# A change to a kernel

A Trainium2 kernel in Tile for eight cores. Each change is traced through the code before it is run; then its result is given, and at the end why.

## The inputs

From the reference program:

~~~python
kernel_name = 'mk_macaron_d1_jaxref_r8_72aaf0'
_drawn_inputs = setup_float32
def setup_float32(seed: int=0):
    np.random.seed(seed)
    _w = jnp.asarray
    def _L0_attn_setup():
        import jax, jax.numpy as jnp
        import numpy as np
        N_HEADS = 16
        ROPE_BASE = 10000.0
        def _rope(x):
            B, L, H, Dh = x.shape
            half = Dh // 2
            inv_freq = 1.0 / ROPE_BASE ** (jnp.arange(0, half, dtype=jnp.float32) / half)
            ang = jnp.arange(L, dtype=jnp.float32)[:, None] * inv_freq[None, :]
            cos = jnp.concatenate([jnp.cos(ang), jnp.cos(ang)], axis=-1).astype(x.dtype)
            sin = jnp.concatenate([jnp.sin(ang), jnp.sin(ang)], axis=-1).astype(x.dtype)
            cos = cos[None, :, None, :]
            sin = sin[None, :, None, :]
            x1, x2 = (x[..., :half], x[..., half:])
            rot = jnp.concatenate([-x2, x1], axis=-1)
            return x * cos + rot * sin
        key = jax.random.key(0)
        k1, k2, k3 = jax.random.split(key, 3)
        B, L, D = (2, 256, 128)
        x = jax.random.normal(k1, (B, L, D), dtype=jnp.float32)
        w_qkv = jax.random.normal(k2, (3 * D, D), dtype=jnp.float32) * D ** (-0.5)
        w_out = jax.random.normal(k3, (D, D), dtype=jnp.float32) * D ** (-0.5)
        return {'x': x, 'w_qkv': w_qkv, 'w_out': w_out}
    _L0_attn_in = _L0_attn_setup()
    def _L0_ffn_setup():
        import jax, jax.numpy as jnp
        import numpy as np
        B, S, D, E, F = (2, 256, 128, 14, 256)
        key = jax.random.key(0)
        k = jax.random.split(key, 4)
        h = jax.random.normal(k[0], (B, S, D), dtype=jnp.float32)
        router_w = jax.random.normal(k[1], (D, E), dtype=jnp.float32) * 0.02
        w1 = jax.random.uniform(k[2], (E, D, F), dtype=jnp.float32, minval=-1.0, maxval=1.0) * float(np.sqrt(6.0 / D))
        w2 = jax.random.uniform(k[3], (E, F, D), dtype=jnp.float32, minval=-1.0, maxval=1.0) * float(np.sqrt(6.0 / F))
        b1 = jnp.zeros((E, F), dtype=jnp.float32)
        b2 = jnp.zeros((E, D), dtype=jnp.float32)
        return {'h': h, 'router_w': router_w, 'w1': w1, 'b1': b1, 'w2': w2, 'b2': b2}
    _L0_ffn_in = _L0_ffn_setup()
    _d = {'L0_attn_x': _L0_attn_in['x'], 'L0_attn_w_qkv': _L0_attn_in['w_qkv'], 'L0_attn_w_out': _L0_attn_in['w_out'], 'L0_ffn_router_w': _L0_ffn_in['router_w'], 'L0_ffn_w1': _L0_ffn_in['w1'], 'L0_ffn_b1': _L0_ffn_in['b1'], 'L0_ffn_w2': _L0_ffn_in['w2'], 'L0_ffn_b2': _L0_ffn_in['b2']}
    _x0 = _d['L0_attn_x']
    _d['L0_attn_x'] = jax.random.normal(jax.random.fold_in(jax.random.key(0), 1), (4, 1024, 128), dtype=_x0.dtype)
    del _x0
    return _d
def setup_float32(seed=0):
    import zlib
    import numpy as np
    out = dict(_drawn_inputs(seed))
    spreads = {'L0_ffn_b1': (0.0, 0.711), 'L0_ffn_b2': (0.0, 0.684)}
    factors = {}
    for name, (base, spread) in spreads.items():
        noise = np.random.default_rng([zlib.crc32(name.encode()), seed]).standard_normal(out[name].shape)
        drawn = base * np.exp(spread * noise) if base else spread * noise
        out[name] = jnp.asarray(drawn.astype(out[name].dtype))
    for name, factor in factors.items():
        out[name] = (out[name] * factor).astype(out[name].dtype)
    return out
def setup_inputs():
    return {k: jnp.asarray(v).astype(jnp.bfloat16) for k, v in setup_float32(0).items()}
~~~

## The kernel

This version passes the check below.

~~~python
from contextlib import nullcontext
from functools import partial
import numpy as np
import ml_dtypes
import concourse.tile as tile
from concourse import mybir
import concourse.bass as bass
from concourse.libnrt import (
    PhysicalAddress,
    get_dma_mask_from_physical,
    logical_to_physical_core_id,
)
BF = mybir.dt.bfloat16
F32 = mybir.dt.float32
U32 = mybir.dt.uint32
AF = mybir.ActivationFunctionType
OP = mybir.AluOpType
ENG = mybir.EngineType
NE = 14
SCALE = 8.0 ** -0.5
SAFE = 64.0
def input_shard_spec():
    return {"L0_attn_x": (("core_a", "core_b"), "hbm", None)}
def _tables():
    p = np.arange(128)
    d = p % 8
    inv = 1.0 / 10000.0 ** (np.arange(4, dtype=np.float32) / 4.0)
    ang = np.arange(1024, dtype=np.float32)[:, None] * inv[None, :].astype(np.float32)
    perm = (4 * np.arange(128)[None, :] + np.arange(4)[:, None]).reshape(-1)
    perm = np.concatenate([perm, 512 + perm])
    c, s = np.cos(ang)[perm], np.sin(ang)[perm]
    cos = c[:, d % 4].T
    sin = s[:, d % 4].T
    tab = np.zeros((2, 128, 1024), np.float32)
    for h in range(2):
        tab[h, :, :512] = cos[:, h * 512 : h * 512 + 512]
        tab[h, :, 512:] = sin[:, h * 512 : h * 512 + 512]
    cf = np.zeros((128, 176), np.float32)
    cf[:, :14] = np.arange(14)[None, :]
    cf[:, 160:] = p[:, None] // 8 == np.arange(16)[None, :]
    cf[:, 18:22] = -0.5
    cf[:, 22] = np.e
    cf[:, 32:160] = np.eye(128)
    cb = np.eye(128).astype(np.float32)
    sel = np.zeros((NE, NE, 128), np.float32)
    for e in range(NE):
        sel[e, e, :] = 1.0
    bf = ml_dtypes.bfloat16
    blk = p[:, None] // 8 == p[None, :] // 8
    blob = np.concatenate([cf.view(bf), cb.astype(bf), blk.astype(bf)], axis=1)
    return tab.astype(bf), blob, sel.astype(bf)
def kernel(tc, ins, outs):
    nc = tc.nc
    x_in, out = ins["L0_attn_x"], outs[0]
    tab_np, cb_np, sel_np = _tables()
    tab_d = nc.inline_tensor(tab_np, name="rope_tab")
    cb_d = nc.inline_tensor(cb_np, name="const_bf16")
    sel_d = nc.inline_tensor(sel_np, name="const_sel")
    pid = nc.sync.partition_id()
    with (
        tc.sbuf_pool(name="const", bufs=1) as cp,
        tc.sbuf_pool(name="work", bufs=2) as wp,
        tc.sbuf_pool(name="probs", bufs=8) as prp,
        tc.psum_pool(name="ps", bufs=1) as pp,
    ):
        x0 = cp.tile([128, 4, 128], BF, name="x0")
        nc.sync.dma_start(out=x0[:], in_=x_in[0].rearrange("(p t) d -> p t d", t=4))
        cblob = cp.tile([128, 608], BF, name="cblob")
        nc.scalar.dma_start(out=cblob[:], in_=cb_d[:, :])
        w1 = cp.tile([128, NE, 256], BF, name="w1")
        nc.sync.dma_start(out=w1[:], in_=ins["L0_ffn_w1"][:, :, :].rearrange("e d f -> d e f"))
        rw = cp.tile([128, NE], BF, name="rw")
        nc.scalar.dma_start(out=rw[:], in_=ins["L0_ffn_router_w"][:, :])
        sel = cp.tile([NE, NE, 128], BF, name="sel")
        nc.scalar.dma_start(out=sel[:], in_=sel_d[:, :, :])
        bias = cp.tile([NE, 384], BF, name="bias")
        wq = cp.tile([128, 4, 128], BF, name="wq")
        nc.scalar.dma_start(
            out=wq[:, :3], in_=ins["L0_attn_w_qkv"][:, :].rearrange("(c p) d -> p c d", p=128)
        )
        nc.scalar.dma_start(out=wq[:, 3], in_=ins["L0_attn_w_out"][:, :])
        w2 = cp.tile([128, NE, 2, 128], BF, name="w2")
        nc.sync.dma_start(
            out=w2[:], in_=ins["L0_ffn_w2"][:, :, :].rearrange("e (p c) d -> p e c d", c=2)
        )
        tab = cp.tile([128, 1024], BF, name="tab")
        nc.sync.dma_start(
            out=tab[:], in_=tab_d[bass.ds(pid % 2, 1), :, :].rearrange("o p f -> p (o f)")
        )
        cf = cblob[:, :352].bitcast(F32)
        ident = cblob[:, 352:480]
        blk = cblob[:, 480:]
        identf = cf[:, 32:160]
        iota = cf[:, :NE]
        neghalf = cf[:, 18:22]
        w1v = w1[:].rearrange("d e (f c) -> d e c f", c=2)
        b1v = bias[:, :256].rearrange("e (f c) -> e c f", c=2)
        b2v = bias[:, 256:]
        warm = cp.tile([128, 512], BF, name="warm")
        nc.vector.memset(warm[:], 0.0)
        def keep_warm(k, tag="acc", bufs=1):
            pz = pp.tile([128, 512], F32, tag=tag, name="pz", bufs=bufs)
            for _ in range(k):
                nc.tensor.matmul(pz[:], warm[:, :128], warm[:], start=True, stop=True)
        vaug = cp.tile([128, 8, 4, 4, 32], BF, name="vaug")
        vflat = vaug[:].rearrange("p k i (w jj) c -> p k (i w) jj c", jj=2)
        nc.gpsimd.memset(vaug[:, :4], 0.0)
        nc.vector.memset(vaug[:, 4:], 0.0)
        nc.gpsimd.dma_start(out=bias[:, :256], in_=ins["L0_ffn_b1"][:, :])
        nc.gpsimd.dma_start(out=bias[:, 256:], in_=ins["L0_ffn_b2"][:, :])
        wT = cp.tile([128, 6, 128], BF, name="wT")
        def prep_weights():
            pw = pp.tile([128, 4, 128], BF, tag="o", name="pw")
            for c in range(4):
                nc.tensor.transpose(pw[:, c], wq[:, c], ident)
            nc.scalar.copy(wT[:, :4], pw[:])
            for c in range(2):
                src = wT[:, c].rearrange("p (h t u) -> p h t u", t=2, u=4)
                dst = wT[:, 4 + c].rearrange("p (h t u) -> p h t u", t=2, u=4)
                nc.gpsimd.tensor_scalar(dst[:, :, 0], src[:, :, 1], -1.0, 1.0, op0=OP.mult, op1=OP.mult)
                nc.gpsimd.tensor_copy(dst[:, :, 1], src[:, :, 0])
        relaxed = [False]
        lastpow = [None]
        busy = set()
        def layernorm(xs, T):
            st = wp.tile([128, T, 6], F32, tag=f"st{T}", name="st")
            mv = wp.tile([128, T, 2], F32, tag=f"mv{T}", name="mv")
            for t in range(T):
                nc.vector.bn_stats(st[:, t], xs[:, t])
            for t in range(T):
                nc.vector.bn_aggr(mv[:, t], st[:, t])
            ve = wp.tile([128, T], F32, tag=f"ve{T}", name="ve")
            nc.vector.tensor_scalar(ve[:], mv[:, :, 1], 1e-5, None, op0=OP.add)
            rs = wp.tile([128, T], F32, tag=f"rs{T}", name="rs")
            lastpow[0] = nc.gpsimd.tensor_tensor(rs[:], ve[:], neghalf[:, :T], op=OP.pow)
            yield
            if relaxed[0]:
                yield
            h = wp.tile([128, T, 128], BF, tag=f"h{T}", name="h")
            for t in range(T):
                nc.vector.tensor_scalar(
                    h[:, t], xs[:, t], mv[:, t, 0:1], rs[:, t : t + 1], op0=OP.subtract, op1=OP.mult
                )
            return h
        def transposed(h, T, key):
            ps = pp.tile([128, T, 128], BF, tag="m", name="psT")
            for t in range(T):
                nc.tensor.transpose(ps[:, t], h[:, t], ident)
            hT = wp.tile([128, T * 128], BF, tag=f"hT{key}", name="hT", bufs=4)
            nc.vector.tensor_copy(hT[:], ps[:].rearrange("p t n -> p (t n)"))
            return hT
        def front(xs, T, use_act):
            n = T * 128
            h = yield from layernorm(xs, T)
            yield
            hT = transposed(h, T, f"f{T}")
            yield
            lg = pp.tile([128, T, 16], F32, tag="m", name="lg")
            for t in range(T):
                nc.tensor.matmul(lg[:, t, :NE], hT[:, t * 128 : t * 128 + 128], rw[:], start=True, stop=True)
            ls = wp.tile([128, T, NE], F32, tag=f"ls{T}", name="ls")
            mx = wp.tile([128, T, 8], F32, tag=f"mx{T}", name="mx")
            ix = wp.tile([128, T, 8], U32, tag=f"ix{T}", name="ix")
            oh = wp.tile([128, T, NE], BF, tag=f"oh{T}", name="oh")
            for t in range(T):
                nc.vector.max(mx[:, t], lg[:, t, :NE])
            for t in range(T):
                nc.vector.max_index(ix[:, t], mx[:, t], lg[:, t, :NE])
            ixf = wp.tile([128, T], F32, tag=f"ixf{T}", name="ixf")
            nc.vector.tensor_copy(ixf[:], ix[:, :, 0])
            for t in range(T):
                nc.vector.tensor_scalar(oh[:, t], iota, ixf[:, t : t + 1], None, op0=OP.is_equal)
            nc.vector.tensor_copy(ls[:], lg[:, :, :NE])
            yield
            if relaxed[0]:
                yield
            po = pp.tile([NE, n], BF, tag="m", name="po")
            for t in range(T):
                nc.tensor.transpose(po[:, t * 128 : t * 128 + 128], oh[:, t], ident)
            ohT = wp.tile([NE, n], BF, tag=f"ohT{T}", name="ohT", bufs=4)
            nc.vector.tensor_copy(ohT[:], po[:])
            yield
            sh = wp.tile([128, T, NE], F32, tag=f"sh{T}", name="sh")
            nc.gpsimd.tensor_tensor(
                sh[:], ls[:], mx[:, :, 0:1].to_broadcast([128, T, NE]), op=OP.subtract
            )
            ex = wp.tile([128, T, NE], F32, tag=f"ex{T}", name="ex", bufs=4)
            if use_act:
                nc.scalar.activation(ex[:], sh[:], AF.Exp)
            else:
                nc.gpsimd.tensor_tensor(
                    ex[:], cf[:, 22:23].unsqueeze(1).to_broadcast([128, T, NE]), sh[:], op=OP.pow
                )
            return hT[:], ohT[:], ex
        def gate(ex, T):
            sm = wp.tile([128, T], F32, tag=f"sm{T}", name="sm", bufs=4)
            nc.vector.reduce_sum(sm[:], ex[:], axis=mybir.AxisListType.X)
            gw = wp.tile([128, T], F32, tag=f"gw{T}", name="gw", bufs=4)
            nc.vector.reciprocal(gw[:], sm[:])
            nc.vector.tensor_scalar(gw[:], gw[:], 0.5, None, op0=OP.mult)
            return gw
        def masks_by_dma(M, ohT, T):
            n = T * 128
            dr = tc.dram_tile([NE, n], BF)
            nc.sync.dma_start(out=dr[:, :], in_=ohT)
            nc.sync.dma_start(out=M, in_=dr.unsqueeze(0).to_broadcast([128, NE, n]))
        def hidden(T, tag):
            busy.add(tag)
            return pp.tile([128, 2, T * 128], F32, tag=tag, name="hid")
        def masks(T):
            return wp.tile([128, NE, T * 128], BF, tag=f"M{T}", name="M")
        def moe_up(T, hT, ohT, M, hid, per, lead=2, pool=0):
            n = T * 128
            xm = wp.tile([128, NE, n], BF, tag=f"xm{T}", name="xm")
            chunks = [range(e0, min(e0 + per, NE)) for e0 in range(0, NE, per)]
            def prepare(es):
                ee = slice(es[0], es[-1] + 1)
                eng = nc.gpsimd if es[0] < pool * per else nc.vector
                eng.tensor_tensor(
                    xm[:, ee], M[:, ee], hT.unsqueeze(1).to_broadcast([128, len(es), n]), op=OP.mult
                )
            def up(es):
                for e in es:
                    for c in range(2):
                        nc.tensor.matmul(
                            hid[:, c], w1v[:, e, c], xm[:, e], start=(e == 0 and c == 0), stop=False,
                            skip_group_check=True,
                        )
            for k in range(min(lead, len(chunks))):
                prepare(chunks[k])
            for k in range(len(chunks)):
                yield 1
                if k + lead < len(chunks):
                    prepare(chunks[k + lead])
                up(chunks[k])
                if T == 1:
                    yield
            yield
            for c in range(2):
                nc.tensor.matmul(hid[:, c], b1v[:, c], ohT, start=False, stop=(c == 1), skip_group_check=True)
        def up_by_pe(T, cuts, hT, ohT, M, hid):
            n = T * 128
            xm = wp.tile([128, NE, n], BF, tag=f"xm{T}", name="xm")
            last = len(cuts) - 2
            def mask(k):
                e0, e1 = cuts[k], cuts[k + 1]
                pm = pp.tile([128, 4, n], F32, tag="S", name="pm", bufs=2)
                for e in range(e0, e1):
                    nc.tensor.matmul(pm[:, e - e0], sel[:, e], ohT, start=True, stop=True)
                nc.scalar.copy(M[:, e0:e1], pm[:, : e1 - e0])
            def mul(k):
                ee = slice(cuts[k], cuts[k + 1])
                nc.vector.tensor_tensor(
                    xm[:, ee], M[:, ee], hT.unsqueeze(1).to_broadcast([128, cuts[k + 1] - cuts[k], n]), op=OP.mult
                )
            def up(k):
                for e in range(cuts[k], cuts[k + 1]):
                    for c in range(2):
                        nc.tensor.matmul(
                            hid[:, c], w1v[:, e, c], xm[:, e], start=(e == 0 and c == 0), stop=False,
                            skip_group_check=True,
                        )
            mask(0)
            mask(1)
            yield
            mul(0)
            yield
            for k in range(last + 1):
                if k + 2 <= last:
                    mask(k + 2)
                if k == 0:
                    yield
                up(k)
                if k < last:
                    mul(k + 1)
                    yield
            for c in range(2):
                nc.tensor.matmul(hid[:, c], b1v[:, c], ohT, start=False, stop=(c == 1), skip_group_check=True)
        def up_aside(hT, ohT, M, hid):
            xm = wp.tile([128, NE, 128], BF, tag="xm1", name="xm")
            cuts = [0, 4, 8, 12, 14]
            for k in range(5):
                if k < 4:
                    e0, e1 = cuts[k], cuts[k + 1]
                    pm = pp.tile([128, 4, 128], F32, tag="m", name="pm")
                    for e in range(e0, e1):
                        nc.tensor.matmul(pm[:, e - e0], sel[:, e], ohT, start=True, stop=True)
                    nc.vector.tensor_copy(M[:, e0:e1], pm[:, : e1 - e0])
                    nc.vector.tensor_tensor(
                        xm[:, e0:e1], M[:, e0:e1], hT.unsqueeze(1).to_broadcast([128, e1 - e0, 128]), op=OP.mult
                    )
                if k > 0:
                    for e in range(cuts[k - 1], cuts[k]):
                        for c in range(2):
                            nc.tensor.matmul(
                                hid[:, c], w1v[:, e, c], xm[:, e], start=(e == 0 and c == 0), stop=False,
                                skip_group_check=True,
                            )
                if k < 4:
                    yield 1
            for c in range(2):
                nc.tensor.matmul(hid[:, c], b1v[:, c], ohT, start=False, stop=(c == 1), skip_group_check=True)
        def moe_gelu(hid, T):
            g = wp.tile([128, 2, T * 128], BF, tag=f"g{T}", name="g")
            nc.scalar.activation(g[:], hid[:], AF.Gelu)
            busy.discard("hid")
            return g
        def moe_down(xs, T, res, ohTs, exs, M, g, on_act, pool=(), tag="o", bufs=1, step=None, gws=None, after=None):
            n = T * 128
            per = T // len(ohTs)
            def bias2():
                for u, ohT in enumerate(ohTs):
                    s = slice(u * per * 128, (u + 1) * per * 128)
                    a = (ohT, b2v) if T == 1 else (b2v, ohT)
                    nc.tensor.matmul(po2[:, s], *a, start=False, stop=True, skip_group_check=True)
            def gates():
                gs = gws or [gate(ex, per) for ex in exs]
                return [gs[t // per][:, t % per : t % per + 1] for t in range(T)]
            gm = wp.tile([128, NE, 2, n], BF, tag=f"gm{T}", name="gm")
            po2 = pp.tile([128, n], F32, tag=tag, name="po2", bufs=bufs)
            busy.add("o")
            step = step or (2 if T == 2 else 4)
            chunks = [range(e0, min(e0 + step, NE)) for e0 in range(0, NE, step)]
            def masked(es):
                ee, ne = slice(es[0], es[-1] + 1), len(es)
                eng = nc.gpsimd if es[0] // step in pool else nc.vector
                eng.tensor_tensor(
                    gm[:, ee],
                    M[:, ee].unsqueeze(2).to_broadcast([128, ne, 2, n]),
                    g[:].unsqueeze(1).to_broadcast([128, ne, 2, n]),
                    op=OP.mult,
                )
            masked(chunks[0])
            with tc.issue_after(after[0].ins) if after else nullcontext():
                for k in pool:
                    masked(chunks[k])
            for k, es in enumerate(chunks):
                yield 1
                if k + 1 < len(chunks) and k + 1 not in pool:
                    masked(chunks[k + 1])
                for e in es:
                    for c in range(2):
                        first = e == 0 and c == 0
                        if T == 1:
                            nc.tensor.matmul(po2[:], gm[:, e, c], w2[:, e, c], start=first, stop=False, skip_group_check=True)
                        else:
                            nc.tensor.matmul(po2[:], w2[:, e, c], gm[:, e, c], start=first, stop=False, skip_group_check=True)
            gw = gates()
            bias2()
            if T == 1:
                nc.vector.scalar_tensor_tensor(
                    res[:, 0], po2[:], gw[0], xs[:, 0], op0=OP.mult, op1=OP.add
                )
                busy.discard("o")
                return
            yield
            oT = wp.tile([128, n], BF, tag=f"oT{T}", name="oT")
            if on_act:
                nc.scalar.copy(oT[:], po2[:])
            else:
                nc.vector.tensor_copy(oT[:], po2[:])
            busy.discard("o")
            yield
            pb = pp.tile([128, T, 128], BF, tag="m", name="pb")
            for t in range(T):
                nc.tensor.transpose(pb[:, t], oT[:, t * 128 : t * 128 + 128], ident)
            for t in range(T):
                nc.vector.scalar_tensor_tensor(
                    res[:, t], pb[:, t], gw[t], xs[:, t], op0=OP.mult, op1=OP.add
                )
        def run(g):
            while True:
                try:
                    next(g)
                except StopIteration as s:
                    return s.value
        x1 = cp.tile([128, 4, 128], F32, name="x1")
        qm = cp.tile([128, 16, 512], BF, name="qm")
        kvo = [cp.tile([128, 512], BF, name=f"kvo{g}") for g in range(2)]
        kvr = [cp.tile([128, 512], BF, name=f"kvr{g}") for g in range(2)]
        qs = {}
        def qkv(g):
            ts = slice(2 * g, 2 * g + 2)
            h2 = yield from layernorm(x1[:, ts], 2)
            yield
            hT = transposed(h2, 2, "a")
            yield
            tags = [dict(tag="S", bufs=2)] * 2 if g == 0 else [dict(tag="hid"), dict(tag="o")]
            pq = pp.tile([128, 2, 256], F32, name="pq", **tags[0])
            pr = pp.tile([128, 2, 256], F32, name="pr", **tags[1])
            for rot, t in ((4, pr), (0, pq)):
                for c in range(2):
                    nc.tensor.matmul(t[:, c], wT[:, (1 - c) + rot], hT[:], start=True, stop=True)
            pv = pp.tile([128, 2, 128], F32, tag="m", name="pv")
            for t in range(2):
                nc.tensor.matmul(pv[:, t], hT[:, t * 128 : t * 128 + 128], wT[:, 2], start=True, stop=True)
            rot = pr
            if g == 0:
                rot = wp.tile([128, 2, 256], BF, tag="rot", name="rot", bufs=1)
                nc.scalar.copy(rot[:], pr[:])
            nc.scalar.copy(kvo[g][:, 256:], pv[:].rearrange("p t d -> p (t d)"))
            yield
            s = slice(g * 256, g * 256 + 256)
            cos, sin = tab[:, s], tab[:, 512 + g * 256 : 768 + g * 256]
            a = wp.tile([128, 2, 256], BF, tag="ra", name="ra")
            b = wp.tile([128, 2, 256], BF, tag="rb", name="rb")
            nc.vector.tensor_tensor(a[:], pq[:], cos.unsqueeze(1).to_broadcast([128, 2, 256]), op=OP.mult)
            nc.vector.tensor_tensor(b[:], rot[:], sin.unsqueeze(1).to_broadcast([128, 2, 256]), op=OP.mult)
            nc.vector.tensor_tensor(kvo[g][:, :256], a[:, 0], b[:, 0], op=OP.add)
            q = wp.tile([128, 256], BF, tag="q", name="q")
            nc.vector.tensor_tensor(q[:], a[:, 1], b[:, 1], op=OP.add)
            qs[g] = q
            def separate(j):
                for h in range(j, 16, 4):
                    nc.vector.tensor_scalar(qm[:, h, s], q[:], cf[:, 160 + h : 161 + h], None, op0=OP.mult)
            separate(0)
            expand_v(kvo[g], 2 * g)
            exchange(g)
            expand_v(kvr[g], 2 * g + 1)
            for j in range(1, 4):
                yield
                separate(j)
        def expand_v(src, slot):
            v = src[:, 256:].rearrange("p (t iw jj d) -> p t iw jj d", t=2, iw=8, jj=2)
            for jj in range(2):
                nc.gpsimd.tensor_copy(
                    vflat[:, 2 * slot : 2 * slot + 2, :, jj, 16 * jj : 16 * jj + 8], v[:, :, :, jj]
                )
        def phys(logical):
            return PhysicalAddress.from_phys(logical_to_physical_core_id(logical))
        def hop(arm, rank):
            base = arm.logical - arm.logical % 8
            dst = phys(base + rank)
            return dst, get_dma_mask_from_physical(arm.pa.phys, dst.phys)
        def exchange(g):
            with tc.collective(
                replica_groups=[list(range(8))], shared_outs=[kvr[g][:]], sems=1, stream=f"x{g}"
            ) as cc:
                (rs,) = cc.sems
                for arm in tc.SwitchCoreId([ENG.Pool], n=128):
                    dst, mask = hop(arm, arm.logical % 8 ^ 1)
                    cc.remote_dma(
                        kvr[g][:], kvo[g][:], remote_sem=rs, pid=dst.pnc, routing_id=dst.rid,
                        dma_engine_mask=mask,
                    )
                    cc.wait_inc(rs, mask.bit_count(), acquire=[kvr[g][:]])
        def both(main, side):
            side = list(side)
            for _ in main:
                for g in list(side):
                    try:
                        next(g)
                    except StopIteration:
                        side.remove(g)
            return side
        def alternate(*gens):
            both(gens[0], gens[1:])
            for g in gens[1:]:
                run(g)
        class Result:
            def __init__(self, g):
                self.g, self.v = g, None
            def __iter__(self):
                self.v = yield from self.g
        def dummy(func):
            d = wp.tile([128, 1], F32, tag="dummy", name="dummy")
            nc.scalar.activation(d[:], cf[:, 22:23], func)
        order = tc.manual_schedule(engines={ENG.PE, ENG.Activation, ENG.DVE})
        order.__enter__()
        ts = [slice(0, 2), slice(2, 4)]
        dummy(AF.Gelu)
        keep_warm(9)
        fr = [Result(front(x0[:, ts[g]], 2, False)) for g in range(2)]
        f0, f1 = (iter(f) for f in fr)
        next(f0)
        next(f1)
        for jj in range(2):
            nc.vector.memset(vflat[:, :, :, jj, 16 * jj + 8 : 16 * jj + 9], 1.0)
        next(f0)
        next(f0)
        keep_warm(3)
        next(f1)
        next(f0)
        keep_warm(1)
        next(f1)
        keep_warm(2)
        next(f0)
        run(f0)
        hT0, ohT0, ex0 = fr[0].v
        M0, M1 = masks(2), masks(2)
        hid0 = hidden(2, "hid")
        keep_warm(2)
        next(f1)
        i0 = up_by_pe(2, [0, 2, 4, 8, 12, 14], hT0, ohT0, M0, hid0)
        next(i0)
        next(i0)
        keep_warm(3)
        next(f1)
        run(f1)
        masks_by_dma(M1[:], fr[1].v[1], 2)
        next(i0)
        keep_warm(1)
        run(i0)
        hT1, ohT1, ex1 = fr[1].v
        g0 = moe_gelu(hid0, 2)
        prep_weights()
        d0 = moe_down(x0[:, ts[0]], 2, x1[:, ts[0]], [ohT0], [ex0], M0, g0, True, pool=(6,))
        next(d0)
        hid1 = hidden(2, "acc")
        i1 = moe_up(2, hT1, ohT1, M1[:], hid1, 2, lead=3, pool=3)
        next(i1)
        for _ in range(8):
            next(d0)
        first = qkv(0)
        next(i1)
        run(d0)
        next(first)
        for _ in range(3):
            next(i1)
        next(first)
        run(i1)
        g1 = moe_gelu(hid1, 2)
        next(first)
        def second():
            yield from moe_down(x0[:, ts[1]], 2, x1[:, ts[1]], [ohT1], [ex1], M1, g1, False, pool=(5, 6))
            yield from qkv(1)
        sec = second()
        next(sec)
        next(first)
        dummy(AF.Exp)
        keep_warm(6)
        next(first)
        x2 = cp.tile([128, 4, 128], F32, name="x2")
        xo = cp.tile([128, 4, 128], BF, name="xo")
        kts = []
        for g in range(2):
            for src in (kvo[g], kvr[g]):
                kts += [src[:, :128], src[:, 128:256]]
        side = []
        crowded = [False]
        latest = [None]
        def attention():
            pend = []
            accs = {}
            for t0, T, keys, key_acc, off, done in phases:
                QB = T * 128
                nk = 512 // QB
                qs = slice(t0 * 128, t0 * 128 + QB)
                for k0 in range(keys[0], keys[1], nk):
                    for j in range(4):
                        pts = []
                        for ih in range(2):
                            sp = pp.tile([128, 2, nk, QB], F32, tag="S", name="sp", bufs=2)
                            for kk in range(nk):
                                for i2 in range(2):
                                    i = ih * 2 + i2
                                    r = slice(32 * i, 32 * i + 32) if crowded[0] else slice(0, 128)
                                    nc.tensor.matmul(
                                        sp[:, i2, kk], kts[k0 + kk][r], qm[r, 4 * i + j, qs],
                                        start=True, stop=True,
                                    )
                            pt = prp.tile([128, 2, nk, QB], BF, tag="pt", name="pt")
                            latest[0] = nc.scalar.activation(pt[:], sp[:], AF.Exp, scale=SCALE)
                            pts.append(pt)
                            if ih == 0:
                                yield
                        if len(pend) == 2 or not crowded[0]:
                            while pend:
                                pend.pop(0)()
                        fresh = key_acc not in accs
                        if fresh:
                            accs[key_acc] = pp.tile([128, 2, QB], F32, tag="acc", name="acc")
                        a = accs[key_acc][:, :, off : off + QB]
                        end = done if k0 + nk == keys[1] and j == 3 else None
                        pend.append(partial(weigh, a, pts, k0, j, nk, fresh, t0, T, end))
                        yield
            for p in pend:
                p()
        def weigh(acc, pts, k0, j, nk, fresh, t0, T, done):
            for kk in range(nk):
                for i in range(4):
                    r = slice(32 * i, 32 * i + 32)
                    nc.tensor.matmul(
                        acc[r, j // 2], vaug[:, k0 + kk, i, j], pts[i // 2][:, i % 2, kk],
                        start=fresh and kk == 0, stop=done is not None and kk == nk - 1,
                        skip_group_check=True,
                    )
            if done is not None:
                of = wp.tile([128, 2, T * 128], F32, tag=f"of{T}", name="of")
                nc.vector.tensor_copy(of[:], acc)
                side.append(chain(normalise(of, t0, T), done))
        def normalise(of, t0, T):
            yield
            while not settled:
                yield
            pt_ = pp.tile([128, T, 2, 128], F32, tag="m", name="ptT")
            for t in range(T):
                for w in range(2):
                    nc.tensor.transpose(pt_[:, t, w], of[:, w, t * 128 : t * 128 + 128], identf)
            rc = wp.tile([128, T, 2, 8], F32, tag=f"rc{T}", name="rc")
            nc.vector.reciprocal(rc[:], pt_[:].rearrange("p t w (h c) -> p t w h c", c=16)[:, :, :, :, 8])
            ot = wp.tile([128, T, 128], BF, tag=f"ot{T}", name="ot")
            for t in range(T):
                pt5 = pt_[:, t].rearrange("p w (i jj c) -> p w i jj c", i=4, jj=2)
                o5 = ot[:, t].rearrange("p (i w jj d) -> p i w jj d", i=4, w=2, jj=2)
                rc5 = rc[:, t].rearrange("p w (i jj) -> p w i jj", jj=2)
                for w in range(2):
                    nc.vector.tensor_tensor(
                        o5[:, :, w], pt5[:, w, :, :, :8],
                        rc5[:, w].unsqueeze(3).to_broadcast([128, 4, 2, 8]), op=OP.mult,
                    )
            yield
            pa = pp.tile([128, T, 128], BF, tag="m", name="pa")
            for t in range(T):
                nc.tensor.transpose(pa[:, t], ot[:, t], ident)
            at = wp.tile([128, T, 128], BF, tag=f"at{T}", name="at")
            nc.vector.tensor_copy(at[:], pa[:])
            yield
            pj = pp.tile([128, T, 128], F32, tag="m", name="pj")
            for t in range(T):
                nc.tensor.matmul(pj[:, t], at[:, t], wT[:, 3], start=True, stop=True)
            nc.vector.tensor_tensor(x2[:, t0 : t0 + T], pj[:], x1[:, t0 : t0 + T], op=OP.add)
            if t0 < 2:
                nc.vector.copy_predicated(x2[:, t0], unsafe[:].to_broadcast([128, 128]), x2s[:, t0])
        class Early:
            M = hid = None
            ohTs, gws = [None, None], [None, None]
            def tile(self, t):
                hT, ohT, ex = yield from front(x2[:, t : t + 1], 1, True)
                self.ohTs[t] = ohT
                if self.M is None:
                    self.M, self.hid = masks(2), hidden(2, "hid")
                s = slice(t * 128, t * 128 + 128)
                masks_by_dma(self.M[:, :, s], ohT, 1)
                for _ in range(3):
                    yield
                self.gws[t] = gate(ex, 1)
                for _ in range(4):
                    yield
                yield from moe_up(1, hT, ohT, self.M[:, :, s], self.hid[:, :, s], 4)
        bound = cp.tile([128, 6], F32, name="bound")
        unsafe = cp.tile([128, 1], U32, name="unsafe")
        x2s = cp.tile([128, 4, 128], F32, name="x2s")
        ones = cp.tile([128, 128], BF, name="ones")
        nc.gpsimd.memset(x2s[:], 0.0)
        nc.gpsimd.memset(ones[:], 1.0)
        def squares(*srcs):
            sq = wp.tile([128, 2, 256], BF, tag="sq", name="sq", bufs=3)
            for n, src in enumerate(srcs):
                nc.gpsimd.tensor_tensor(sq[:, n], src, src, op=OP.mult)
            return sq[:, : len(srcs)]
        def largest(sq, cols):
            n = sq.shape[1]
            ps = pp.tile([128, 2, 256], F32, tag="m", name="psn")
            mm = nc.tensor.matmul(
                ps[:, :n].rearrange("p n c -> p (n c)"), blk, sq.rearrange("p n c -> p (n c)"),
                start=True, stop=True,
            )
            return mm, nc.vector.reduce_max(cols, ps[:, :n], axis=mybir.AxisListType.X)
        def guard():
            while 0 not in qs:
                yield
            qk0 = squares(qs[0][:], kvo[0][:, :256])
            r0 = squares(kvr[0][:, :256])
            for _ in range(6):
                yield
            largest(qk0, bound[:, 0:2])
            yield
            largest(r0, bound[:, 2:3])
            while 1 not in qs:
                yield
            qk1 = squares(qs[1][:], kvo[1][:, :256])
            r1 = squares(kvr[1][:, :256])
            for _ in range(4):
                yield
            near = [*largest(qk1, bound[:, 3:5]), latest[0]]
            for eng, inst in zip((ENG.PE, ENG.DVE, ENG.Activation), near):
                with tc.issue_after(inst.ins):
                    tc.mark_branch_hint_location("exact", hint=0, engines=[eng])
            yield
            yield
            largest(r1, bound[:, 5:6])
            yield
            m = wp.tile([128, 2], F32, tag="m2", name="m2")
            nc.vector.tensor_tensor(m[:, 0:1], bound[:, 0:1], bound[:, 3:4], op=OP.max)
            nc.vector.tensor_tensor(m[:, 1:2], bound[:, 1:2], bound[:, 2:3], op=OP.max)
            for c in (4, 5):
                nc.vector.tensor_tensor(m[:, 1:2], m[:, 1:2], bound[:, c : c + 1], op=OP.max)
            nc.vector.tensor_tensor(m[:, 0:1], m[:, 0:1], m[:, 1:2], op=OP.mult)
            ok = wp.tile([128, 1], BF, tag="ok", name="ok")
            nc.vector.tensor_scalar(ok[:], m[:, 0:1], (SAFE / SCALE) ** 2, None, op0=OP.is_le)
            yield
            yield
            pc = pp.tile([128, 1], F32, tag="m", name="pc")
            nc.tensor.matmul(pc[:], ones[:], ok[:], start=True, stop=True)
            nc.vector.tensor_scalar(unsafe[:], pc[:], 127.5, None, op0=OP.is_lt)
            yield
            yield
            yield
            flag = nc.values_load(
                unsafe[0:1, 0:1], engines=[ENG.PE, ENG.Activation, ENG.DVE], min_val=0, max_val=1
            )
            yield
            with tc.If(flag, label="exact"):
                exact()
            settled.append(True)
        settled = []
        qmf = qm[:].rearrange("p h n -> p (h n)")
        def exact():
            sp = pp.tile([128, 4, 256], F32, tag="S", name="spx", bufs=2)
            pT = pp.tile([128, 8, 128], BF, tag="S", name="pTx", bufs=2)
            po = pp.tile([128, 64, 8], F32, tag="m", name="pox")
            pr = wp.tile([128, 8, 128], BF, tag="prx", name="prx", bufs=1)
            pc = wp.tile([128, 8, 128], BF, tag="pcx", name="pcx", bufs=1)
            vx = wp.tile([128, 8, 128], BF, tag="vx", name="vx", bufs=1)
            mx = wp.tile([128, 2], F32, tag="mxx", name="mxx", bufs=1)
            sums = wp.tile([128, 2, 64], F32, tag="sumx", name="sumx", bufs=1)
            o = wp.tile([128, 64, 8], BF, tag="ox", name="ox", bufs=1)
            at = wp.tile([128, 128], BF, tag="atx", name="atx", bufs=1)
            spf, prf = (a[:].rearrange("p n c -> p (n c)") for a in (sp, pr))
            vx4 = vx[:].rearrange("p k (a jj d) -> p k a jj d", jj=2, d=8)
            pof, of = (a[:].rearrange("p n c -> p (n c)") for a in (po, o))
            te, ve, ac = nc.tensor, nc.vector, nc.scalar
            with tc.tile_critical(sync_engine=ENG.DVE, name="exact"):
                sem = tc.alloc_semaphore("exact", fresh=True)
                done = 0
                def step(eng, base, *insts):
                    nonlocal done
                    eng.wait_ge(sem, base + done)
                    for inst in insts[:-1]:
                        inst()
                    insts[-1]().then_inc(sem, 1)
                    done += 1
                step(ve, 0, *[
                    partial(ve.tensor_copy, vx4[:, :, :, jj], vflat[:, :, :, jj, 16 * jj : 16 * jj + 8])
                    for jj in range(2)
                ])
                with nc.Fori(0, 64, 1, engines=[ENG.PE, ENG.Activation, ENG.DVE]) as i:
                    h, t = i % 16, i // 16
                    b = i * 7
                    step(te, b, *[
                        partial(
                            te.matmul, sp[:, k], qmf[:, bass.ds(h * 512 + t * 128, 128)], src[:, :256],
                            start=True, stop=True,
                        )
                        for k, src in enumerate((kvo[0], kvr[0], kvo[1], kvr[1]))
                    ])
                    step(ve, b, partial(ve.reduce_max, mx[:, 0:1], spf, axis=mybir.AxisListType.X))
                    step(ve, b, partial(ve.tensor_scalar, mx[:, 1:2], mx[:, 0:1], -SCALE, None, op0=OP.mult))
                    step(ac, b, partial(
                        ac.activation, prf, spf, AF.Exp, bias=mx[:, 1:2], scale=SCALE,
                        accum_out=sums[:, 0, bass.ds(i, 1)],
                    ))
                    step(te, b, *[partial(te.transpose, pT[:, k], pr[:, k], ident) for k in range(8)])
                    step(ve, b, partial(ve.tensor_copy, pc[:], pT[:]))
                    step(te, b, *[
                        partial(
                            te.matmul, pof[:, bass.ds(i * 8, 8)], pc[:, k], vx[:, k, bass.ds(h * 8, 8)],
                            start=k == 0, stop=k == 7,
                        )
                        for k in range(8)
                    ])
                done = 1 + 64 * 7
                step(ve, 0, partial(ve.reciprocal, sums[:, 1], sums[:, 0]))
                step(ve, 0, partial(
                    ve.tensor_tensor, o[:], po[:], sums[:, 1].unsqueeze(2).to_broadcast([128, 64, 8]), op=OP.mult
                ))
                for t in range(4):
                    step(te, 0, partial(te.transpose, pT[:, 0], of[:, t * 128 : t * 128 + 128], ident))
                    step(ve, 0, partial(ve.tensor_copy, at[:], pT[:, 0]))
                    step(te, 0, partial(te.matmul, sp[:, 0, :128], at[:], wT[:, 3], start=True, stop=True))
                    step(ve, 0, partial(ve.tensor_tensor, x2s[:, t], sp[:, 0, :128], x1[:, t], op=OP.add))
                step(ve, 0, partial(ve.tensor_copy, x1[:, 2:4], x2s[:, 2:4]))
                step(ve, 0, partial(ve.memset, qm[:, :, 256:], 0.0))
                for jj in range(2):
                    step(ve, 0, partial(ve.memset, vflat[:, :, :, jj, 16 * jj : 16 * jj + 8], 0.0))
        early = Early()
        third = {}
        def third_up():
            hT, ohT, ex = yield from front(x2[:, 2:3], 1, True)
            M = masks(1)
            hid = hidden(1, "o")
            yield from up_aside(hT, ohT, M, hid)
            third.update(hid=hid, M=M, ohT=ohT, gw=gate(ex, 1))
        def others(leftover):
            g = moe_gelu(early.hid, 2)
            yield
            yield from leftover
            g3 = moe_gelu(third["hid"], 1)
            third["down"] = moe_down(
                x2[:, 2:3], 1, xo[:, 2:3], [third["ohT"]], None, third["M"], g3, False, pool=range(1, 7), step=2,
                gws=[third["gw"]], after=lastpow,
            )
            yield from moe_down(
                x2[:, 0:2], 2, xo[:, 0:2], early.ohTs, None, early.M, g, True, pool=(12, 13), tag="acc", step=1,
                gws=early.gws,
            )
        def last():
            hT, ohT, ex = yield from front(x2[:, 3:4], 1, False)
            M, hid = masks(1), hidden(1, "hid")
            yield from up_by_pe(1, [0, 4, 8, 12, 14], hT, ohT, M, hid)
            gw = gate(ex, 1)
            g = moe_gelu(hid, 1)
            yield
            yield from moe_down(
                x2[:, 3:4], 1, xo[:, 3:4], [ohT], None, M, g, False, pool=(3,), tag="S", bufs=2, gws=[gw]
            )
        def chain(*gens):
            for g in gens:
                yield from g
        allx = [cp.tile([128, 7, 256], BF, name=f"allx{p}") for p in range(2)]
        outv = out[:, :, :].rearrange("b (h p t) d -> p (b h) (t d)", h=2, t=4)
        def gather(p):
            xof = xo[:, 2 * p : 2 * p + 2].rearrange("p t d -> p (t d)")
            cols = slice(256 * p, 256 * p + 256)
            with tc.collective(
                replica_groups=[list(range(8))], shared_outs=[allx[p][:]], sems=1, stream=f"gather{p}"
            ) as cc:
                (rs,) = cc.sems
                for arm in tc.SwitchCoreId([ENG.Pool], n=128):
                    rank = arm.logical % 8
                    if rank != 0:
                        dst, mask = hop(arm, 0)
                        cc.remote_dma(
                            allx[p][:, rank - 1], xof, remote_sem=rs, pid=dst.pnc, routing_id=dst.rid,
                            dma_engine_mask=mask,
                        )
                    else:
                        cc.wait_entry_barrier(synchronizes=[])
                        base = arm.logical
                        tot = 0
                        for r in range(1, 8):
                            tot += get_dma_mask_from_physical(phys(base + r).phys, arm.pa.phys).bit_count()
                        cc.wait_inc(rs, tot, acquire=[allx[p][:]])
            if p == 0:
                nc.gpsimd.dma_start(out=outv[:, 0, cols], in_=xof)
                nc.gpsimd.dma_start(out=outv[:, 1:8, cols], in_=allx[p][:])
            else:
                nc.sync.dma_start(out=outv[:, 0, cols], in_=xof)
                nc.sync.dma_start(out=outv[:, 1:5, cols], in_=allx[p][:, :4])
                nc.scalar.dma_start(out=outv[:, 5:8, cols], in_=allx[p][:, 4:])
        relaxed[0] = True
        def blank():
            for p in range(2):
                nc.vector.memset(allx[p][:], 0.0)
                yield
        phases = [
            (0, 2, (0, 4), "a", 0, None),
            (0, 1, (4, 8), "a", 0, early.tile(0)),
            (1, 1, (4, 8), "a", 128, early.tile(1)),
            (2, 1, (0, 8), "b", 0, third_up()),
            (3, 1, (0, 8), "c", 0, last()),
        ]
        side += [first, sec, chain(guard(), blank())]
        weight = {}
        for _ in attention():
            total = 0
            for g in list(side):
                w = weight.get(id(g), 0)
                if total + w <= 1:
                    total += w
                    try:
                        weight[id(g)] = next(g) or 0
                    except StopIteration:
                        side.remove(g)
            crowded[0] = total >= 1
        relaxed[0] = False
        end = side.pop()
        fill = others(chain(*side))
        steps = "E E E EE TE ET EET T ET E ET E ET E EE . . E T".split()
        warmth = [1, 2, 1, 1, 1, 1, 1, 1]
        for n, _ in enumerate(end):
            if n < len(warmth):
                keep_warm(warmth[n], "S", 2)
            for c in steps[n] if n < len(steps) else "E":
                if c != ".":
                    next(fill if c == "E" else third["down"], None)
        run(fill)
        run(third["down"])
        order.__exit__(None, None, None)
        gather(0)
        gather(1)
~~~

## The check

Each version is built for the chip and then run in the instruction-level simulator with its race detector on. The run must end, and the outputs must be finite and agree with the reference within bounds. A version can fail by a data race, a semaphore race, a deadlock, NaN or inf, wrong values, a read of memory that it has not written, or a refusal by the build. The simulator fills memory that was never written with NaN and refuses most reads of bytes that still belong to an earlier tile. Tile gives a tile its slot at its first write; tiles of one tag take their slots in the order in which the code first writes them, while other ready work may be reordered; a deadlock over slots is found when the kernel is built. The race detector takes semaphore waits and drains, with what follows from them, as order. Queue order serves between TensorE's matmuls and transposes, except in the row-tile case below; on another engine it does not order a compute instruction's write after an earlier compute instruction's read, whatever the distance. It also counts as data races, when nothing orders them, two engines on one PSUM bank and 32-partition quadrant, reads included; two matmuls from different row tiles of one tiling mode into one bank and quadrant; and two Pool instructions in which different Q7 cores both read or both write the same 16 partitions, the cores being counted from each operand's start partition. A wait on an engine's compute instruction covers its earlier compute instructions. Most reads of SBUF or PSUM bytes last written under another tensor's name are refused, padding included.

## Change 1, to the kernel above

~~~diff
--- before.py
+++ after.py
@@ -121,6 +121,7 @@
                 nc.gpsimd.tensor_copy(dst[:, :, 1], src[:, :, 0])
         relaxed = [False]
         lastpow = [None]
+        ended = []
         busy = set()
         def layernorm(xs, T):
             st = wp.tile([128, T, 6], F32, tag=f"st{T}", name="st")
@@ -209,7 +210,7 @@
             return pp.tile([128, 2, T * 128], F32, tag=tag, name="hid")
         def masks(T):
             return wp.tile([128, NE, T * 128], BF, tag=f"M{T}", name="M")
-        def moe_up(T, hT, ohT, M, hid, per, lead=2, pool=0):
+        def moe_up(T, hT, ohT, M, hid, per, lead=2, pool=0, late=False):
             n = T * 128
             xm = wp.tile([128, NE, n], BF, tag=f"xm{T}", name="xm")
             chunks = [range(e0, min(e0 + per, NE)) for e0 in range(0, NE, per)]
@@ -228,12 +229,14 @@
                         )
             for k in range(min(lead, len(chunks))):
                 prepare(chunks[k])
+            while late and not ended:
+                yield
             for k in range(len(chunks)):
                 yield 1
                 if k + lead < len(chunks):
                     prepare(chunks[k + lead])
                 up(chunks[k])
-                if T == 1:
+                if T == 1 and not late:
                     yield
             yield
             for c in range(2):
@@ -274,30 +277,6 @@
                 if k < last:
                     mul(k + 1)
                     yield
-            for c in range(2):
-                nc.tensor.matmul(hid[:, c], b1v[:, c], ohT, start=False, stop=(c == 1), skip_group_check=True)
-        def up_aside(hT, ohT, M, hid):
-            xm = wp.tile([128, NE, 128], BF, tag="xm1", name="xm")
-            cuts = [0, 4, 8, 12, 14]
-            for k in range(5):
-                if k < 4:
-                    e0, e1 = cuts[k], cuts[k + 1]
-                    pm = pp.tile([128, 4, 128], F32, tag="m", name="pm")
-                    for e in range(e0, e1):
-                        nc.tensor.matmul(pm[:, e - e0], sel[:, e], ohT, start=True, stop=True)
-                    nc.vector.tensor_copy(M[:, e0:e1], pm[:, : e1 - e0])
-                    nc.vector.tensor_tensor(
-                        xm[:, e0:e1], M[:, e0:e1], hT.unsqueeze(1).to_broadcast([128, e1 - e0, 128]), op=OP.mult
-                    )
-                if k > 0:
-                    for e in range(cuts[k - 1], cuts[k]):
-                        for c in range(2):
-                            nc.tensor.matmul(
-                                hid[:, c], w1v[:, e, c], xm[:, e], start=(e == 0 and c == 0), stop=False,
-                                skip_group_check=True,
-                            )
-                if k < 4:
-                    yield 1
             for c in range(2):
                 nc.tensor.matmul(hid[:, c], b1v[:, c], ohT, start=False, stop=(c == 1), skip_group_check=True)
         def moe_gelu(hid, T):
@@ -779,20 +758,24 @@
         def third_up():
             hT, ohT, ex = yield from front(x2[:, 2:3], 1, True)
             M = masks(1)
+            masks_by_dma(M[:], ohT, 1)
+            gw = gate(ex, 1)
+            for _ in range(4):
+                yield
             hid = hidden(1, "o")
-            yield from up_aside(hT, ohT, M, hid)
-            third.update(hid=hid, M=M, ohT=ohT, gw=gate(ex, 1))
-        def others(leftover):
-            g = moe_gelu(early.hid, 2)
-            yield
-            yield from leftover
-            g3 = moe_gelu(third["hid"], 1)
-            third["down"] = moe_down(
-                x2[:, 2:3], 1, xo[:, 2:3], [third["ohT"]], None, third["M"], g3, False, pool=range(1, 7), step=2,
+            third.update(hid=hid, M=M, ohT=ohT, gw=gw)
+            yield from moe_up(1, hT, ohT, M[:], hid, 4, lead=4, late=True)
+        def third_down():
+            g = moe_gelu(third["hid"], 1)
+            yield from moe_down(
+                x2[:, 2:3], 1, xo[:, 2:3], [third["ohT"]], None, third["M"], g, False, pool=range(1, 7), step=2,
                 gws=[third["gw"]], after=lastpow,
             )
+        def early_down():
+            g = moe_gelu(early.hid, 2)
+            yield
             yield from moe_down(
-                x2[:, 0:2], 2, xo[:, 0:2], early.ohTs, None, early.M, g, True, pool=(12, 13), tag="acc", step=1,
+                x2[:, 0:2], 2, xo[:, 0:2], early.ohTs, None, early.M, g, True, pool=(4, 5), tag="acc", step=1,
                 gws=early.gws,
             )
         def last():
@@ -841,9 +824,10 @@
                 nc.scalar.dma_start(out=outv[:, 5:8, cols], in_=allx[p][:, 4:])
         relaxed[0] = True
         def blank():
-            for p in range(2):
-                nc.vector.memset(allx[p][:], 0.0)
-                yield
+            with tc.issue_after(lastpow[0].ins):
+                for p in range(2):
+                    nc.gpsimd.memset(allx[p][:], 0.0)
+            yield
         phases = [
             (0, 2, (0, 4), "a", 0, None),
             (0, 1, (4, 8), "a", 0, early.tile(0)),
@@ -866,17 +850,18 @@
             crowded[0] = total >= 1
         relaxed[0] = False
         end = side.pop()
-        fill = others(chain(*side))
-        steps = "E E E EE TE ET EET T ET E ET E ET E EE . . E T".split()
-        warmth = [1, 2, 1, 1, 1, 1, 1, 1]
+        ended.append(True)
+        fill = dict(E=early_down(), T=third_down(), L=chain(*side))
+        steps = "ELL LLE LLE EET EEE ET EET T ET E ET E ET E E . . . T".split()
+        warmth = [0, 0, 1, 1, 1, 1, 1, 1]
         for n, _ in enumerate(end):
             if n < len(warmth):
                 keep_warm(warmth[n], "S", 2)
             for c in steps[n] if n < len(steps) else "E":
                 if c != ".":
-                    next(fill if c == "E" else third["down"], None)
-        run(fill)
-        run(third["down"])
+                    next(fill[c], None)
+        for g in fill.values():
+            run(g)
         order.__exit__(None, None, None)
         gather(0)
         gather(1)
~~~

### Trace

1. The diff, hunk by hunk.
 - `ended = []` is added, a Python flag.
 - `moe_up` gains `late`. It yields until `ended` is set and drops the extra `T == 1` yield when late.
 - `up_aside` goes, and with it three to four "m" PSUM tiles (`pm`) and the mask matmuls and copies for `M1`.
 - `third_up` fills its mask by `masks_by_dma`, computes `gate` early, takes `hid` on tag "o", calls `moe_up(..., 4, lead=4, late=True)`.
 - `others` splits into `third_down` and `early_down`. Pool chunks change from (12, 13) to (4, 5).
 - `blank` moves the `allx` memsets from DVE to Pool under `issue_after(lastpow[0].ins)`.
 - The tail loop has generators E, T, L and new `steps` and `warmth`, with two zero counts.

2. Will the third tile's up projection be whole before its Gelu reads it? Old code ran `yield from leftover` first; now only the step string orders L before T. Attention yields: phase 0 has 2×4×2 = 16, phases 1 and 2 have 8 each, phases 3 and 4 have 16 each, so bodies 1–16, 17–24, 25–32, 33–48, 49–64. A phase's last `weigh` runs in the next phase's first j, between its first and second yield, if `crowded` is false.

3. Is `crowded` false at body 49? Tile 0 is spawned before body 26. `settled`: `sec` sets `qs[1]` at body 14, `guard` then takes 4 yields, reaches `largest(qk1)` at 18, r1 at 20, `ok` at 21, `pc` at 23, the load at 26 and `settled.append` at 27. Tile 0's second next is body 27, after guard in `side`, so it is not delayed. Its 18th next, body 43, yields 1; totals of 1 then fall at bodies 44, 46, 48, 50. Body 49 gives 0. Tile 1, started at 34, first yields 1 at 51. So `crowded` is false at 49 and the third chain joins `side` for body 50.

4. The third chain has 15 nexts, bodies 50–64, never skipped because its weight is 0. Nexts 1–3 are `normalise`; 4 enters `layernorm`; 5 relaxed; 6 `h`; 7 `transposed`; 8 router; 9 relaxed; 10 `ohT`; 11 `ex`, mask DMA, `gate`; 12–14 yields; 15 runs `hidden`, `third.update`, four `prepare` calls, and stops at `while late and not ended`. Thus `third` is filled before the tail.

5. Tail: the last pending `weigh` appends the chain of `last()` after body 64, so `side.pop()` takes that one. `side` is left with the third chain only: `first`, `sec`, guard/blank, tile 0 (ends at 52) and tile 1 (27th next at 60) are done. L trips: L1 yields at k=0; L2 `up(0)`; L3 `up(1)`; L4 `up(2)`; L5 `up(3)` and the trailing yield; L6 the `b1v` matmuls. The steps "ELL LLE LLE" hold exactly six L. The first T is at n=3, so the Gelu is written after the bias. Tight, yet exact.

6. What of `after=lastpow`? The tail body n=3 follows the fourth next of `end`, which has just issued `last()`'s pow. The Pool chunks 1–6 of `third_down` therefore queue behind that pow, which itself waits on DVE `ve` written earlier. No cycle: DVE's `masked(chunks[0])` needs only `g` and `M`.

7. Slots. Tag "xm1" (2): tile 0, tile 1, third, last. Third's first write is at body 64, after tile 0's matmuls at 52; last's is in the tail, after tile 1's at 60. Tag "M1" (2): third and last only. `ohT`, `ex`, `gw`, `hTf1` have 4 slots for four tiles. Tag "o": qkv(1)'s `pr` was read at body 14, then third's `hid`, then third's `po2`, first written after the Gelu that frees `hid`. "hid": `early_down`'s Gelu at n=0 precedes `last()`'s hidden. "acc": the final accumulator is copied to `of` before the tail and `po2` writes at n=2. "m": each use is written and consumed inside one step.

8. Does `keep_warm(0, "S", 2)` hurt? It calls `pp.tile` and writes nothing. A slot is given at the first write, so this tile takes none, and nothing reads it. With n < 8, warming ends before `last()`'s `up_by_pe` (next 9) and `po2` use "S".

9. `masks_by_dma(M[:], ohT, 1)`: the DRAM tile is [14, 128] and the destination [128, 14, 128]; shapes agree, all 128 partitions are written before `prepare` reads `M`. Inputs to `tensor_tensor` all start at partition 0 in SBUF. The `hid` group: `start` only at e=0, c=0, which by the Trainium skill's PSUM page clears the bits over the bank, so the c=1 columns overwrite first and then add. `hid` is 2×128 fp32, 1 KiB, one bank.

10. Pool chunks (4, 5) of `early_down`, step 1: `masked(chunks[k + 1])` skips 4 and 5, the loop over `pool` issues them, and chunk 0 plus k+1 covers the rest of 0–13. Each element of `gm` is written once before its matmul. Operands are SBUF, which Pool may touch.

11. `blank`: at body 27 `lastpow[0]` is qkv(1)'s pow from body 9, not None, and on Pool like the memsets. Tile 0's pow comes only at 29. The edge points backwards in program order, over `tc.If`, in the same direction as ordinary dependencies. Might peers' remote DMA writes into `allx` race with a Pool memset? `gather` declares `shared_outs=[allx[p][:]]`, and senders need it ready. The printed lines do not show the ready signal's wait, but the memset is a tracked write to the declared tensor. Both memsets are plain SBUF writes to different tiles and precede both gathers in program order.

12. Forecast: no fault was met. The riskiest new access is the Gelu's read of `third["hid"]`, closed by six L steps before the first T, with the chain parked at body 64. Residual doubt rests on the unwritten `pz` tile and the Pool-to-collective order. A pass is expected.

Verdict before the run: it passes the check (chance of passing: 80 in 100).

### Result

The version passed the check.

## Why change 1 passed

A near version deadlocked:

~~~text
concourse.bass_interp.DeadlockException: Deadlock detected!
Tile po2_2737 (needed by I-2765, InstMatmult from kernel.py::324) is waiting for a slot of tag 'o' of pool 'ps' (bufs=1); all of that tag's slots are held by hid_2637.
If the tiles on a line above must be live at the same time, raise bufs= for their tag or give some of them another tag.
Core 0, ins I-2766, InstMatmult from kernel.py::324 deadlocked waiting for instruction I-2765, InstMatmult from kernel.py::324 to start in instruction I-2766
Core 0, ins I-2767, InstMatmult from kernel.py::324 deadlocked waiting for instruction I-2766, InstMatmult from kernel.py::324 to start in instruction I-2767
[cut]
~~~

From that version to this one:

~~~diff
--- before.py
+++ after.py
@@ -853,5 +853,5 @@
         ended.append(True)
         fill = dict(E=early_down(), T=third_down(), L=chain(*side))
-        steps = "EL LLE LLE EET EEE ET EET T ET E ET E ET E E . . . T".split()
+        steps = "ELL LLE LLE EET EEE ET EET T ET E ET E ET E E . . . T".split()
         warmth = [0, 0, 1, 1, 1, 1, 1, 1]
         for n, _ in enumerate(end):
~~~

The easiest place to break was the third tile's `hid` on tag "o", which has one slot and which `third_down`'s `po2` takes next. Releasing it needs every access to `hid` written, including the two `b1v` matmuls that close `moe_up`.

At body 64 the third chain is parked at `while late and not ended:`. It then takes six L trips: the first reaches `yield 1` at k=0, trips two to five issue `up(0)` to `up(3)`, and the sixth issues the bias matmuls. "ELL LLE LLE" holds 2+2+2 = 6, and the first T stands later, in "EET" at n=3.

The near version's "EL LLE LLE" holds five. Its sixth trip came only from `for g in fill.values():`, in the order E, T, L, so the `b1v` matmuls were written after `po2`'s matmuls. `manual_schedule` fixes the order on PE. `po2` waited for `hid`'s slot while a later PE instruction still had to use `hid`. The message says this: `po2_2737` waits for tag 'o', "held by hid_2637". It does not name the `b1v` matmuls; that half is read from the code, where the sixth L trip writes exactly those matmuls.

The rule on slots comes from the message and from what the check states. The near version's deadlock gives no program, so nothing of it reaches a chip.

The trace in hindsight. Step 5 decided it, with step 4 placing the chain: body 50 plus 14 is body 64, and the recount of six L trips against six printed agrees. Step 2 rightly said that only the step string orders L before T.

Step 1 says "three to four" `pm` tiles; the removed loop makes four. 

The pass settles, for the simulator, the doubts of step 12: the `pz` tile of `keep_warm(0, "S", 2)` that nothing writes, and the Pool memsets of `allx` before the gathers. On the latter, step 11 rested on an order that it said the printed lines do not show.

To carry over. When a generator that finishes a PSUM tile is driven by a hand-written step string under a manual schedule, count its trips to the last matmul and check that they all precede the first step that writes the next tile of that one-slot tag.
